# A change to a kernel

A Trainium2 kernel in Tile for eight cores. Each change is traced through the code before it is run; then its result is given, and at the end why.

## The inputs

From the reference program:

~~~python
kernel_name = 'mk_flamingo_gated_d1_seqx_r2_437b8b'
~~~

The reference program's inputs, by name, type and shape, before any split over the cores:

~~~text
x: bfloat16 [8, 1024, 512]
ctx_768: bfloat16 [8, 1024, 384]
g_xattn: bfloat16 [1]
g_ffn: bfloat16 [1]
L0_xattn_Wq: bfloat16 [512, 512]
L0_xattn_Wk: bfloat16 [384, 512]
L0_xattn_Wv: bfloat16 [384, 512]
L0_xattn_Wo: bfloat16 [512, 512]
L0_xattn_bo: bfloat16 [512]
L0_ffn_Wq: bfloat16 [512, 512]
L0_ffn_bq: bfloat16 [512]
L0_ffn_Wk: bfloat16 [512, 512]
L0_ffn_bk: bfloat16 [512]
L0_ffn_Wv: bfloat16 [512, 512]
L0_ffn_bv: bfloat16 [512]
L0_ffn_Wp: bfloat16 [512, 512]
L0_ffn_bp: bfloat16 [512]
L0_ffn_Wr: bfloat16 [15, 512]
L0_ffn_br: bfloat16 [15]
L0_ffn_Ws: bfloat16 [2, 512]
L0_ffn_bs: bfloat16 [2]
L0_ffn_temperature: bfloat16 [16, 1, 1]
L0_ffn_query_embedding: bfloat16 [16, 1, 32]
~~~

## The kernel

This version passes the check below.

~~~python
from concourse import bass, mybir
from concourse.masks import make_identity
BF = mybir.dt.bfloat16
F32 = mybir.dt.float32
I32 = mybir.dt.int32
AF = mybir.ActivationFunctionType
ALU = mybir.AluOpType
AX = mybir.AxisListType
GROUPS = [list(range(8))]
LN_EPS = 1e-5
F_SHIFT = -28.0
R_LO = 1e-30
R_HI = 1e25
def input_shard_spec():
    allc = ("core_a", "core_b", "hbm")
    return {"x": (allc, None, None), "ctx_768": (allc, None, None)}
def exact_path(tc, ins, out):
    nc = tc.nc
    V, S, T, G, SP = nc.vector, nc.scalar, nc.tensor, nc.gpsimd, nc.sync
    gd = nc.dram_tensor("gath_exact", [8, 128, 4096], BF)
    def bcast(ap, p=128):
        return ap.unsqueeze(0).to_broadcast([p] + list(ap.shape))
    with tc.sbuf_pool(name="ec", bufs=1) as ec, tc.sbuf_pool(name="ew", bufs=2) as ew, \
            tc.psum_pool(name="es", bufs=2) as es, tc.psum_pool(name="et", bufs=1) as et, \
            tc.psum_pool(name="em", bufs=2) as em:
        def load(nm, shape, src, tag=None):
            t = ec.tile(shape, BF, name=nm, tag=tag or nm)
            SP.dma_start(out=t[:], in_=src)
            return t
        def load_w(nm, a):
            return load("e_" + nm, [128, a, 512], ins[nm][:, :].rearrange("(a p) o -> p a o", p=128), tag=f"wl{a}")
        def load_b(nm, ap, n):
            return load("e_" + nm, [128, n], bcast(ap))
        x_sb = load("e_x", [128, 8, 512], ins["x"][0].rearrange("(t p) d -> p t d", p=128))
        c_sb = load("e_c", [128, 8, 384], ins["ctx_768"][0].rearrange("(t p) d -> p t d", p=128))
        ident = ec.tile([128, 128], BF, name="e_id")
        make_identity(nc, ident[:])
        nhalf = ec.tile([128, 16], F32, name="e_nh")
        V.memset(nhalf[:], -0.5)
        g2 = ec.tile([128, 2], BF, name="e_g2")
        SP.dma_start(out=g2[:, 0:1], in_=bcast(ins["g_xattn"][:]))
        SP.dma_start(out=g2[:, 1:2], in_=bcast(ins["g_ffn"][:]))
        tg = ec.tile([128, 2], F32, name="e_tg")
        S.activation(tg[:], g2[:], AF.Exp, scale=2.0)
        V.tensor_scalar(tg[:], tg[:], 1.0, None, op0=ALU.add)
        V.reciprocal(tg[:], tg[:])
        V.tensor_scalar(tg[:], tg[:], -2.0, 1.0, op0=ALU.mult, op1=ALU.add)
        tm = load_b("L0_ffn_temperature", ins["L0_ffn_temperature"][:, 0, 0], 16)
        sp = ec.tile([128, 16], F32, name="e_sp")
        V.scalar_tensor_tensor(sp[:], tm[:], -1.0, tm[:], op0=ALU.mult, op1=ALU.min)
        S.activation(sp[:], sp[:], AF.Exp)
        S.activation(sp[:], sp[:], AF.Ln, bias=1.0)
        V.scalar_tensor_tensor(sp[:], tm[:], 0.0, sp[:], op0=ALU.max, op1=ALU.add)
        V.tensor_scalar(sp[:], sp[:], 32.0 ** -0.5, None, op0=ALU.mult)
        def tpose(dst, srcs, p=128):
            pt = et.tile([128, 8, 128], BF, name="e_tp")
            for i, s in enumerate(srcs):
                T.transpose(pt[:, i, 0:p], s, ident[0:p, 0:p])
            V.tensor_copy(dst, pt[:, 0:len(srcs), 0:p])
        def rows_T(dst, src, n):
            for t in range(8):
                tpose(dst[:, :, t * 128:(t + 1) * 128], [src[:, t, i * 128:(i + 1) * 128] for i in range(n)])
        def norm_T(dst, src):
            for t in range(8):
                st = ew.tile([128, 6], F32, name="e_st")
                mv = ew.tile([128, 2], F32, name="e_mv")
                V.bn_stats(st[:], src[:, t, :])
                V.bn_aggr(mv[:], st[:])
                rs = ew.tile([128, 1], F32, name="e_rs")
                G.tensor_scalar(rs[:], mv[:, 1:2], 1.0, LN_EPS, op0=ALU.mult, op1=ALU.add)
                G.tensor_tensor(rs[:], rs[:], nhalf[:, 0:1], op=ALU.pow)
                xn = ew.tile([128, 512], BF, name="e_xn")
                V.tensor_scalar(xn[:], src[:, t, :], mv[:, 0:1], rs[:], op0=ALU.subtract, op1=ALU.mult)
                tpose(dst[:, :, t * 128:(t + 1) * 128], [xn[:, i * 128:(i + 1) * 128] for i in range(4)])
        def cols(dst, w, n, src):
            for ct in range(4):
                for c in range(2):
                    p = em.tile([128, 512], F32, name="e_pj")
                    for i in range(n):
                        T.matmul(p[:], w[:, i, ct * 128:(ct + 1) * 128], src[:, i, c * 512:(c + 1) * 512],
                                 start=i == 0, stop=i == n - 1)
                    V.tensor_copy(dst[:, ct, c * 512:(c + 1) * 512], p[:])
        def rows(src, w, n, evac):
            for t in range(8):
                p = em.tile([128, 512], F32, name="e_pj")
                for i in range(n):
                    T.matmul(p[:], src[:, i, t * 128:(t + 1) * 128], w[:, i, :], start=i == 0, stop=i == n - 1)
                evac(t, p)
        def attend(dst, qT, kT, v, nh, hd, scale):
            for t in range(8):
                for h in range(nh):
                    r0, ct = (h * hd) % 128, (h * hd) // 128
                    s = es.tile([128, 1024], F32, name="e_s")
                    for c in range(2):
                        T.matmul(s[:, c * 512:(c + 1) * 512], qT[r0:r0 + hd, ct, t * 128:(t + 1) * 128],
                                 kT[r0:r0 + hd, ct, c * 512:(c + 1) * 512], start=True, stop=True)
                    nb = ew.tile([128, 1], F32, name="e_nb")
                    V.tensor_reduce(nb[:], s[:], axis=AX.X, op=ALU.max)
                    V.tensor_scalar(nb[:], nb[:], -scale, None, op0=ALU.mult)
                    p = ew.tile([128, 1024], BF, name="e_p")
                    sm = ew.tile([128, 1], F32, name="e_sm")
                    S.activation(p[:], s[:], AF.Exp, bias=nb[:], scale=scale, accum_out=sm[:])
                    V.reciprocal(sm[:], sm[:])
                    pT = ew.tile([128, 8, 128], BF, name="e_pT")
                    tpose(pT[:], [p[:, k * 128:(k + 1) * 128] for k in range(8)])
                    o = em.tile([128, 512], F32, name="e_pj")
                    for k in range(8):
                        T.matmul(o[:, 0:hd], pT[:, k, :], v[:, k, h * hd:(h + 1) * hd], start=k == 0, stop=k == 7)
                    V.tensor_scalar(dst[:, t, h * hd:(h + 1) * hd], o[:, 0:hd], sm[:], None, op0=ALU.mult)
        cT = ec.tile([128, 3, 1024], BF, name="e_cT")
        xT = ec.tile([128, 4, 1024], BF, name="e_xT")
        qT = ec.tile([128, 4, 1024], BF, name="e_qT")
        kT = ec.tile([128, 4, 1024], BF, name="e_kT")
        v = ec.tile([128, 8, 512], BF, name="e_v")
        o = ec.tile([128, 8, 512], BF, name="e_o")
        x2 = ec.tile([128, 8, 512], F32, name="e_x2")
        rows_T(cT, c_sb, 3)
        norm_T(xT, x_sb)
        cols(qT, load_w("L0_xattn_Wq", 4), 4, xT)
        cols(kT, load_w("L0_xattn_Wk", 3), 3, cT)
        rows(cT, load_w("L0_xattn_Wv", 3), 3, lambda t, p: V.tensor_copy(v[:, t, :], p[:]))
        attend(o, qT, kT, v, 8, 64, 64 ** -0.5)
        rows_T(xT, o, 4)
        bo = load_b("L0_xattn_bo", ins["L0_xattn_bo"][:], 512)
        def add_x(t, p):
            V.tensor_tensor(x2[:, t, :], p[:], bo[:], op=ALU.add)
            V.scalar_tensor_tensor(x2[:, t, :], x2[:, t, :], tg[:, 0:1], x_sb[:, t, :], op0=ALU.mult, op1=ALU.add)
        rows(xT, load_w("L0_xattn_Wo", 4), 4, add_x)
        norm_T(xT, x2)
        def load_wT(nm):
            w = load_w(nm, 4)
            wT = ec.tile([128, 4, 512], BF, name="e_wT", tag="wT")
            for it in range(4):
                tpose(wT[:, it, :].rearrange("p (a o) -> p a o", a=4), [w[:, a, it * 128:(it + 1) * 128] for a in range(4)])
            return wT
        bias = {n: load_b(f"L0_ffn_{n}", ins[f"L0_ffn_{n}"][:], 512) for n in ("bq", "bk", "bv", "bp")}
        qe = load_b("L0_ffn_query_embedding", ins["L0_ffn_query_embedding"][:, 0, :].flatten(), 512)
        def heads(ap):
            return ap.rearrange("p (h d) -> p h d", d=32)
        def q_row(t, p):
            q = ew.tile([128, 512], F32, name="e_q")
            V.tensor_tensor(q[:], p[:], bias["bq"][:], op=ALU.add)
            sq = ew.tile([128, 512], F32, name="e_sq")
            V.tensor_tensor(sq[:], q[:], q[:], op=ALU.mult)
            n = ew.tile([128, 16], F32, name="e_n")
            V.tensor_reduce(n[:], heads(sq[:]), axis=AX.X, op=ALU.add)
            G.tensor_tensor(n[:], n[:], nhalf[:], op=ALU.pow)
            V.tensor_tensor(heads(q[:]), heads(q[:]), n[:].unsqueeze(2).to_broadcast([128, 16, 32]), op=ALU.mult)
            V.tensor_tensor(o[:, t, :], q[:], qe[:], op=ALU.add)
        rows(xT, load_wT("L0_ffn_Wq"), 4, q_row)
        rows_T(qT, o, 4)
        def k_row(t, p):
            q = ew.tile([128, 512], F32, name="e_q")
            V.tensor_tensor(q[:], p[:], bias["bk"][:], op=ALU.add)
            V.tensor_tensor(heads(o[:, t, :]), heads(q[:]), sp[:].unsqueeze(2).to_broadcast([128, 16, 32]), op=ALU.mult)
        rows(xT, load_wT("L0_ffn_Wk"), 4, k_row)
        rows_T(kT, o, 4)
        rows(xT, load_wT("L0_ffn_Wv"), 4, lambda t, p: V.tensor_tensor(v[:, t, :], p[:], bias["bv"][:], op=ALU.add))
        attend(o, qT, kT, v, 16, 32, 1.0)
        rows_T(xT, o, 4)
        wrs = ec.tile([17, 512], BF, name="e_wrs")
        SP.dma_start(out=wrs[0:15, :], in_=ins["L0_ffn_Wr"][:, :])
        SP.dma_start(out=wrs[15:17, :], in_=ins["L0_ffn_Ws"][:, :])
        brs = ec.tile([128, 17], BF, name="e_brs")
        SP.dma_start(out=brs[:, 0:15], in_=bcast(ins["L0_ffn_br"][:]))
        SP.dma_start(out=brs[:, 15:17], in_=bcast(ins["L0_ffn_bs"][:]))
        wrsT = ec.tile([128, 4, 17], BF, name="e_wrsT")
        tpose(wrsT[:], [wrs[:, i * 128:(i + 1) * 128] for i in range(4)], 17)
        g = ec.tile([128, 8], F32, name="e_g")
        def gate(t, p):
            l = ew.tile([128, 17], F32, name="e_l")
            V.tensor_tensor(l[:], p[:, 0:17], brs[:], op=ALU.add)
            m8 = ew.tile([128, 8], F32, name="e_m8")
            V.max(m8[:], l[:, 0:15])
            m2 = ew.tile([128, 1], F32, name="e_m2")
            V.tensor_reduce(m2[:], l[:, 15:17], axis=AX.X, op=ALU.max)
            e = ew.tile([128, 20], F32, name="e_e")
            V.tensor_scalar(e[:, 0:15], l[:, 0:15], m8[:, 0:1], None, op0=ALU.subtract)
            V.tensor_scalar(e[:, 15:18], m8[:, 0:3], m8[:, 0:1], None, op0=ALU.subtract)
            V.tensor_scalar(e[:, 18:20], l[:, 15:17], m2[:], None, op0=ALU.subtract)
            S.activation(e[:], e[:], AF.Exp)
            sm = ew.tile([128, 3], F32, name="e_s3")
            V.tensor_reduce(sm[:, 0:1], e[:, 0:15], axis=AX.X, op=ALU.add)
            V.tensor_reduce(sm[:, 1:2], e[:, 18:20], axis=AX.X, op=ALU.add)
            V.tensor_reduce(sm[:, 2:3], e[:, 15:18], axis=AX.X, op=ALU.add)
            V.reciprocal(sm[:, 0:2], sm[:, 0:2])
            sw = ew.tile([128, 2], F32, name="e_sw")
            V.tensor_scalar(sw[:], e[:, 18:20], sm[:, 1:2], None, op0=ALU.mult)
            a = ew.tile([128, 2], F32, name="e_a")
            V.tensor_tensor(a[:, 0:1], sm[:, 2:3], sm[:, 0:1], op=ALU.mult)
            V.scalar_tensor_tensor(a[:, 0:1], a[:, 0:1], 3.0, sw[:, 1:2], op0=ALU.mult, op1=ALU.mult)
            V.tensor_reduce(a[:, 1:2], sw[:], axis=AX.X, op=ALU.add)
            V.scalar_tensor_tensor(a[:, 0:1], a[:, 1:2], sw[:, 0:1], a[:, 0:1], op0=ALU.mult, op1=ALU.add)
            V.tensor_scalar(g[:, t:t + 1], a[:, 0:1], 2.0, None, op0=ALU.mult)
        for t in range(8):
            p = em.tile([128, 512], F32, name="e_pj")
            for i in range(4):
                T.matmul(p[:, 0:17], xT[:, i, t * 128:(t + 1) * 128], wrsT[:, i, :], start=i == 0, stop=i == 3)
            gate(t, p)
        def fin(t, p):
            q = ew.tile([128, 512], F32, name="e_q")
            V.scalar_tensor_tensor(q[:], p[:], g[:, t:t + 1], bias["bp"][:], op0=ALU.mult, op1=ALU.add)
            V.scalar_tensor_tensor(o[:, t, :], q[:], tg[:, 1:2], x2[:, t, :], op0=ALU.mult, op1=ALU.add)
        rows(xT, load_wT("L0_ffn_Wp"), 4, fin)
        with tc.collective(replica_groups=GROUPS, shared_outs=[gd[:, :, :]], sems=1) as cc:
            (recv,) = cc.sems
            inc = cc.remote_dma_broadcast_einops(gd[:, :, :], o[:].rearrange("p t c -> p (t c)"),
                                                 remote_sem=recv, repeat="R p f -> S R p f")
            cc.wait_inc(recv, inc, acquire=[gd[:, :, :]])
        for r in range(8):
            SP.dma_start(out=out[r, :, :].rearrange("(t p) d -> p t d", p=128),
                         in_=gd[r, :, :].rearrange("p (t d) -> p t d", d=512))
def kernel(tc, ins, outs):
    nc = tc.nc
    out = outs[0]
    with tc.sbuf_pool(name="fl", bufs=1) as fl:
        bad = main_path(tc, ins, out, fl)
    with tc.If(bad != 0):
        exact_path(tc, ins, out)
def main_path(tc, ins, out, fl):
    nc = tc.nc
    V, S, T, G, SP = nc.vector, nc.scalar, nc.tensor, nc.gpsimd, nc.sync
    x_d = ins["x"][0]
    c_d = ins["ctx_768"][0]
    from contextlib import ExitStack
    with ExitStack() as es:
        cst = es.enter_context(tc.sbuf_pool(name="cst", bufs=1))
        wk = es.enter_context(tc.sbuf_pool(name="wk", bufs=2))
        pp = es.enter_context(tc.sbuf_pool(name="pp", bufs=14))
        ps = es.enter_context(tc.psum_pool(name="ps", bufs=1))
        ring = {"s": [0, 2], "av": [6], "mm": [7, 5, 4]}
        turn = {"s": 0, "av": 0, "mm": 0}
        def bank(kind, shape, dt):
            r = ring[kind]
            b = r[turn[kind] % len(r)]
            turn[kind] += 1
            n = "x".join(str(v) for v in shape[1:]) + ("b" if dt == BF else "")
            nm = f"{kind}{b}_{n}"
            return ps.tile(shape, dt, name=nm, tag=nm, offset=b * 2048)
        x_sb = cst.tile([128, 8, 512], BF, name="x_sb", tag="G0")
        x2 = cst.tile([128, 8, 512], F32, name="x2")
        cT = cst.tile([128, 3, 1024], BF, name="cT", tag="Y")
        xnT = cst.tile([128, 8, 4, 128], BF, name="xnT", tag="G1")
        wq = cst.tile([128, 4, 512], BF, name="wq", tag="B")
        wkk = cst.tile([128, 3, 512], BF, name="wkk")
        wv = cst.tile([128, 3, 512], BF, name="wv")
        wo = cst.tile([128, 4, 512], BF, name="wo")
        qT = cst.tile([128, 4, 1024], BF, name="qT", tag="G2")
        kT = cst.tile([128, 4, 1024], BF, name="kT", tag="G3")
        vx = cst.tile([128, 8, 8, 66], BF, name="vx")
        fkT = cst.tile([128, 4, 1024], BF, name="fkT")
        vf = cst.tile([128, 8, 16, 34], BF, name="vf")
        wT = [cst.tile([128, 4, 512], BF, name=f"wT{i}") for i in range(4)]
        wrsT = cst.tile([128, 4, 17], BF, name="wrsT")
        wrs = cst.tile([17, 512], BF, name="wrs")
        ident = cst.tile([128, 128], BF, name="ident")
        ones = cst.tile([128, 128], BF, name="ones")
        bo_b = cst.tile([128, 512], BF, name="bo_b")
        bq_b = cst.tile([128, 512], BF, name="bq_b")
        bv_b = cst.tile([128, 512], BF, name="bv_b")
        bp_b = cst.tile([128, 512], BF, name="bp_b")
        qe_b = cst.tile([128, 512], BF, name="qe_b")
        brs_b = cst.tile([128, 17], BF, name="brs_b")
        bk_c = cst.tile([128, 4], BF, name="bk_c")
        bk_f = cst.tile([128, 4], F32, name="bk_f")
        tm_r = cst.tile([128, 16], BF, name="tm_r")
        spk = cst.tile([128, 4], F32, name="spk")
        sp1 = cst.tile([128, 16], F32, name="sp1")
        bps = cst.tile([128, 512], F32, name="bps")
        bos = cst.tile([128, 512], F32, name="bos")
        g2 = cst.tile([128, 2], BF, name="g2")
        tg = cst.tile([128, 2], F32, name="tg")
        eps = cst.tile([128, 1], F32, name="eps")
        rr = cst.tile([128, 192], F32, name="rr")
        rx = rr[:, 0:64].rearrange("p (c a q h) -> p c a q h", c=4, a=4, q=2)
        rf = rr[:, 64:192].rearrange("p (c a q h) -> p c a q h", c=4, a=4, q=2)
        def bcast(ap, p=128):
            return ap.unsqueeze(0).to_broadcast([p] + list(ap.shape))
        SP.dma_start(out=x_sb[:, 0, :], in_=x_d[0:128, :])
        S.dma_start(out=x_sb[:, 1, :], in_=x_d[128:256, :])
        G.dma_start(out=tm_r[:], in_=bcast(ins["L0_ffn_temperature"][:, 0, 0]))
        G.dma_start(out=g2[:, 0:1], in_=bcast(ins["g_xattn"][:]))
        G.dma_start(out=g2[:, 1:2], in_=bcast(ins["g_ffn"][:]))
        wk_d = ins["L0_xattn_Wk"][:, :].rearrange("(a p) o -> p a o", p=128)
        wq_d = ins["L0_xattn_Wq"][:, :].rearrange("(a p) o -> p a o", p=128)
        S.dma_start(out=wkk[:, :, 0:128], in_=wk_d[:, :, 0:128])
        S.dma_start(out=wq[:, :, 0:128], in_=wq_d[:, :, 0:128])
        for lo, hi in ((0, 256), (256, 512), (512, 1024)):
            SP.dma_start_transpose(out=cT[:, :, lo:hi], in_=c_d[lo:hi, :])
        S.dma_start(out=wkk[:, :, 128:512], in_=wk_d[:, :, 128:512])
        S.dma_start(out=wq[:, :, 128:512], in_=wq_d[:, :, 128:512])
        SP.dma_start(out=wv[:], in_=ins["L0_xattn_Wv"][:, :].rearrange("(a p) o -> p a o", p=128))
        SP.dma_start(out=x_sb[:, 2:4, :], in_=x_d[256:512, :].rearrange("(t p) c -> p t c", p=128))
        SP.dma_start(out=x_sb[:, 4:8, :], in_=x_d[512:1024, :].rearrange("(t p) c -> p t c", p=128))
        for i, nm in ((0, "Wk"), (2, "Wq"), (1, "Wv"), (3, "Wp")):
            SP.dma_start_transpose(out=wT[i][:], in_=ins["L0_ffn_" + nm][:, :])
        SP.dma_start(out=wo[:], in_=ins["L0_xattn_Wo"][:, :].rearrange("(a p) o -> p a o", p=128))
        SP.dma_start(out=bo_b[:], in_=bcast(ins["L0_xattn_bo"][:]))
        with nc.allow_non_contiguous_dma(reason="tiny per-partition parameters"):
            SP.dma_start(out=bk_c[:], in_=ins["L0_ffn_bk"][:].rearrange("(t p) -> p t", p=128))
        SP.dma_start(out=bp_b[:], in_=bcast(ins["L0_ffn_bp"][:]))
        SP.dma_start(out=bq_b[:], in_=bcast(ins["L0_ffn_bq"][:]))
        SP.dma_start(out=qe_b[:], in_=bcast(ins["L0_ffn_query_embedding"][:, 0, :].flatten()))
        SP.dma_start(out=bv_b[:], in_=bcast(ins["L0_ffn_bv"][:]))
        SP.dma_start(out=wrs[0:15, :], in_=ins["L0_ffn_Wr"][:, :])
        SP.dma_start(out=wrs[15:17, :], in_=ins["L0_ffn_Ws"][:, :])
        SP.dma_start(out=brs_b[:, 0:15], in_=bcast(ins["L0_ffn_br"][:]))
        SP.dma_start(out=brs_b[:, 15:17], in_=bcast(ins["L0_ffn_bs"][:]))
        make_identity(nc, ident[:])
        V.memset(eps[:], LN_EPS)
        V.memset(ones[:], 1.0)
        junk = wk.tile([128, 512], BF, name="junk", tag="osf")
        V.memset(junk[:], 0.0)
        G.memset(vx[:, :, :, 64:65], 1.0)
        G.memset(vf[:, :, :, 32:33], 1.0)
        def transpose(dst, srcs, eng=None):
            n = len(srcs)
            p = bank("mm", [128, 8, 128], BF)
            for i, v in enumerate(srcs):
                T.transpose(p[:, i, :], v, ident[:])
            src = p[:, 0:n, :]
            if len(dst.shape) == 4:
                src = src.rearrange("p (a b) c -> p a b c", a=dst.shape[1])
            (S.copy if eng is S else V.tensor_copy)(dst, src)
        xn = {}
        def ln_a(src, c, i, key):
            if i == 0:
                xn[(key, c)] = (wk.tile([128, 2, 2], F32, name="mv", bufs=4), wk.tile([128, 2], F32, name="rs", bufs=4))
            mv, rs = xn[(key, c)]
            st = wk.tile([128, 6], F32, name="st", bufs=4)
            V.bn_stats(st[:], src[:, 2 * c + i, :])
            V.bn_aggr(mv[:, i, :], st[:])
        def ln_rs(c, key):
            mv, rs = xn[(key, c)]
            S.activation(rs[:], mv[:, :, 1], AF.Ln, bias=eps[:])
            S.activation(rs[:], rs[:], AF.Exp, scale=-0.5)
        def ln_b(src, c, key):
            mv, rs = xn.pop((key, c))
            v = xn[(key, c)] = wk.tile([128, 2, 512], BF, name="xn")
            for i in range(2):
                V.tensor_scalar(v[:, i, :], src[:, 2 * c + i, :], mv[:, i, 0:1], rs[:, i:i + 1], op0=ALU.subtract,
                                op1=ALU.mult)
        def crossbar(dst, src, c):
            SP.dma_start_transpose(out=dst[:, 2 * c:2 * c + 2].rearrange("p i k q -> p (i k) q"),
                                   in_=src[:].rearrange("p i c -> p (i c)"))
        def x_lna(c):
            ln_a(x_sb, c, 0, "x")
            ln_a(x_sb, c, 1, "x")
        def x_lnb(c):
            ln_b(x_sb, c, "x")
        def x_lnc(c):
            crossbar(xnT, xn.pop(("x", c)), c)
        def x_lnc0(i, eng=None):
            transpose(xnT[:, i], [xn[("x", 0)][:, i, k * 128:(k + 1) * 128] for k in range(4)], eng)
        def x_res(t):
            G.tensor_tensor(x2[:, t, :], x_sb[:, t, :], bos[:], op=ALU.add)
        def x_q(ct0, n, c, eng=None):
            p = bank("mm", [128, 2, 256], F32)
            for j in range(n):
                ct = ct0 + j
                for i in range(4):
                    T.matmul(p[:, j, :].rearrange("p (a b) -> p a b", a=2), wq[:, i, ct * 128:(ct + 1) * 128],
                             xnT[:, 2 * c:2 * c + 2, i, :],
                             start=i == 0, stop=i == 3, skip_group_check=True)
            (S.copy if eng is S else V.tensor_copy)(qT[:, ct0:ct0 + n, c * 256:(c + 1) * 256], p[:, 0:n, :])
        def x_k(ct, c, eng=None):
            p = bank("mm", [128, 512], F32)
            for i in range(3):
                T.matmul(p[:], wkk[:, i, ct * 128:(ct + 1) * 128], cT[:, i, c * 512:(c + 1) * 512],
                         start=i == 0, stop=i == 2)
            (S.copy if eng is S else V.tensor_copy)(kT[:, ct, c * 512:(c + 1) * 512], p[:])
        def x_k2(ct, c, eng=None):
            p = bank("mm", [128, 256], F32)
            for i in range(3):
                T.matmul(p[:], wkk[:, i, ct * 128:(ct + 1) * 128], cT[:, i, c * 256:(c + 1) * 256],
                         start=i == 0, stop=i == 2)
            (S.copy if eng is S else V.tensor_copy)(kT[:, ct, c * 256:(c + 1) * 256], p[:])
        def x_v(t, eng=None):
            p = bank("mm", [128, 512], F32)
            for i in range(3):
                T.matmul(p[:], cT[:, i, t * 128:(t + 1) * 128], wv[:, i, :], start=i == 0, stop=i == 2)
            (S.copy if eng is S else V.tensor_copy)(vx[:, t, :, 0:64], p[:].rearrange("p (h d) -> p h d", d=64))
        def wrs_transpose():
            p = bank("mm", [128, 4, 18], BF)
            for i in range(4):
                T.transpose(p[:, i, 0:17], wrs[:, i * 128:(i + 1) * 128], ident[0:17, 0:17])
            V.tensor_copy(wrsT[:], p[:, :, 0:17])
        P = {}
        acc = {}
        row0 = [0, 256, 512, 768, 896]
        ntile = [2, 2, 2, 1, 1]
        osb = {}
        late = {}
        def x_s(c, pr, kp):
            s = bank("s", [128, 2, 2, 256], F32)
            for k in range(2):
                for j in range(2):
                    kt = 2 * kp + k
                    T.matmul(s[:, j, k, :], kT[64 * j:64 * j + 64, pr, kt * 128:(kt + 1) * 128],
                             qT[64 * j:64 * j + 64, pr, c * 256:(c + 1) * 256],
                             start=True, stop=True, skip_group_check=True)
            p = pp.tile([128, 2, 2, 256], BF, name="p", tag="p")
            S.activation(p[:], s[:], AF.Exp, scale=64 ** -0.5)
            P[("x", c, pr, kp)] = p
        def x_av(c, pr, kp):
            p = P.pop(("x", c, pr, kp))
            if kp == 0:
                acc["x"] = bank("av", [128, 2, 2, 65], F32)
                if pr == 0:
                    osb[("x", c)] = wk.tile([128, 2, 512], BF, name="osx")
            a = acc["x"]
            for k in range(2):
                for j in range(2):
                    for q in range(2):
                        T.matmul(a[:, q, j, :], p[:, j, k, q * 128:(q + 1) * 128], vx[:, 2 * kp + k, 2 * pr + j, 0:65],
                                 start=kp == 0 and k == 0 and j == 0 and q == 0, stop=kp == 3 and k == 1,
                                 skip_group_check=True)
            if kp == 3:
                r = rx[:, c, pr]
                V.reciprocal(r, a[:, :, :, 64])
                V.tensor_tensor(osb[("x", c)][:, :, pr * 128:(pr + 1) * 128].rearrange("p q (h d) -> p q h d", d=64),
                                a[:, :, :, 0:64], r.unsqueeze(3).to_broadcast([128, 2, 2, 64]), op=ALU.mult)
        def f_s(c, Q, kp, us):
            n = ntile[c]
            nk = 4 // n
            ss = {u: bank("s", [128, 2, nk, n * 128], F32) for u in us}
            for k in range(nk):
                for u in us:
                    for h in range(2):
                        j, kt = 2 * u + h, nk * kp + k
                        T.matmul(ss[u][:, h, k, :].rearrange("p (a b) -> p a b", a=n),
                                 fkT[32 * j:32 * j + 32, Q, kt * 128:(kt + 1) * 128],
                                 late["fqT"][32 * j:32 * j + 32, row0[c] // 128:row0[c] // 128 + n, Q, :],
                                 start=True, stop=True, skip_group_check=True, tile_position=(32 * j, 0))
            for u in us:
                p = pp.tile([128, 2, nk, n * 128], BF, name="p", tag="p")
                S.activation(p[:], ss[u][:], AF.Exp, bias=F_SHIFT)
                P[("f", c, Q, kp, u)] = p
        def f_av(c, Q, kp, u):
            split = c < 2
            n = ntile[c]
            nk = 4 // n
            end = kp == 8 // nk - 1
            p = P.pop(("f", c, Q, kp, u))
            first, last = split or kp == 0, split or end
            if first and u == 0:
                acc["f"] = bank("av", [128, n, 4, 33], F32)
                if Q == 0 and kp == 0:
                    osb[("f", c)] = wk.tile([128, n, 512], BF, name=f"osf{n}", tag="osf")
                    if c == 0:
                        late["part"] = cst.tile([128, 2, 4, 264], F32, name="part")
            a = acc["f"]
            for k in range(nk):
                for j in range(2):
                    for q in range(n):
                        T.matmul(a[:, q, 2 * u + j, :], p[:, j, k, q * 128:(q + 1) * 128],
                                 vf[:, nk * kp + k, 4 * Q + 2 * u + j, 0:33],
                                 start=first and u == 0 and k == 0 and j == 0 and q == 0,
                                 stop=last and k == nk - 1, skip_group_check=True)
            if last and u == 1:
                src = a[:]
                if split:
                    pv = late["part"][:, c, Q].rearrange("p (q h d) -> p q h d", q=2, h=4)
                    if kp == 0:
                        V.tensor_copy(pv, a[:])
                    else:
                        V.tensor_tensor(pv, pv, a[:], op=ALU.add)
                    src = pv
                if end:
                    r = rf[:, c, Q] if c < 3 else rf[:, 3, Q, c - 3:c - 2]
                    V.reciprocal(r, src[:, :, :, 32])
                    V.tensor_tensor(osb[("f", c)][:, :, Q * 128:(Q + 1) * 128].rearrange("p q (h d) -> p q h d", d=32),
                                    src[:, :, :, 0:32], r.unsqueeze(3).to_broadcast([128, n, 4, 32]), op=ALU.mult)
        oT = {}
        def xp1(c, eng=None):
            o = osb[("x", c)]
            oT[c] = wk.tile([128, 2, 4, 128], BF, name="oT")
            crossbar(oT[c], o, 0)
        def xp2(t):
            p = bank("mm", [128, 512], F32)
            o = oT[t // 2]
            for i in range(4):
                T.matmul(p[:], o[:, t % 2, i, :], wo[:, i, :], start=i == 0, stop=i == 3)
            V.scalar_tensor_tensor(x2[:, t, :], p[:], tg[:, 0:1], x2[:, t, :], op0=ALU.mult, op1=ALU.add)
            ln_a(x2, t // 2, t % 2, "y")
        def y_lnb(c):
            ln_b(x2, c, "y")
        def xp3(c, eng=None):
            if c == 0:
                late["ynT"] = cst.tile([128, 8, 4, 128], BF, name="ynT", tag="Y")
            crossbar(late["ynT"], xn.pop(("y", c)), c)
        def x_bp(t):
            G.tensor_tensor(x2[:, t, :], x2[:, t, :], bps[:], op=ALU.add)
        def f_k(cp, c):
            p = bank("mm", [128, 2, 256], F32)
            for j in range(2):
                ct = 2 * cp + j
                for i in range(4):
                    T.matmul(p[:, j, :].rearrange("p (a b) -> p a b", a=2), wT[0][:, i, ct * 128:(ct + 1) * 128],
                             late["ynT"][:, 2 * c:2 * c + 2, i, :],
                             start=i == 0, stop=i == 3, skip_group_check=True)
            for j in range(2):
                ct = 2 * cp + j
                V.tensor_scalar(fkT[:, ct, c * 256:(c + 1) * 256], p[:, j, :], bk_f[:, ct:ct + 1], spk[:, ct:ct + 1],
                                op0=ALU.add, op1=ALU.mult)
        def f_v(t):
            p = bank("mm", [128, 512], F32)
            for i in range(4):
                T.matmul(p[:], late["ynT"][:, t, i, :], wT[1][:, i, :], start=i == 0, stop=i == 3)
            V.tensor_tensor(vf[:, t, :, 0:32], p[:].rearrange("p (h d) -> p h d", d=32),
                            bv_b[:].rearrange("p (h d) -> p h d", d=32), op=ALU.add)
        qrow = {}
        def f_q1(t):
            c, i = t // 2, t % 2
            if i == 0:
                qrow[c] = [wk.tile([128, 2, 512], F32, name="qr", bufs=1), wk.tile([128, 32], F32, name="qs")]
            qr, qs = qrow[c]
            p = bank("mm", [128, 512], F32)
            for k in range(4):
                T.matmul(p[:], late["ynT"][:, t, k, :], wT[2][:, k, :], start=k == 0, stop=k == 3)
            V.tensor_tensor(qr[:, i, :], p[:], bq_b[:], op=ALU.add)
            sq = wk.tile([128, 512], F32, name="sq", bufs=3)
            G.tensor_tensor(sq[:], qr[:, i, :], qr[:, i, :], op=ALU.mult)
            qrow[(c, i, "sq")] = sq
        def f_q1b(t):
            c, i = t // 2, t % 2
            qs, sq = qrow[c][1], qrow.pop((c, i, "sq"))
            V.tensor_reduce(qs[:, i * 16:(i + 1) * 16], sq[:].rearrange("p (h d) -> p h d", d=32), axis=AX.X, op=ALU.add)
        def f_qrs(c):
            qs = qrow[c][1]
            S.activation(qs[:], qs[:], AF.Ln)
            S.activation(qs[:], qs[:], AF.Exp, scale=-0.5)
        def f_q2(c):
            qr, y = qrow[c]
            qb = qrow[(c, "qb")] = wk.tile([128, 2, 512], BF, name="qb")
            for i in range(2):
                E = V if i == 1 else G
                m = wk.tile([128, 512], F32, name="sq", bufs=3)
                E.tensor_tensor(m[:].rearrange("p (h d) -> p h d", d=32), qr[:, i, :].rearrange("p (h d) -> p h d", d=32),
                                y[:, i * 16:(i + 1) * 16].unsqueeze(2).to_broadcast([128, 16, 32]), op=ALU.mult)
                E.tensor_tensor(qb[:, i, :], m[:], qe_b[:], op=ALU.add)
        def f_q3(c, eng=None):
            qb = qrow.pop((c, "qb"))
            if c == 0:
                late["fqT"] = cst.tile([128, 8, 4, 128], BF, name="fqT")
            crossbar(late["fqT"], qb, c)
        hT = {}
        def fp0(c, Q, n):
            if Q == 0:
                hT[c] = wk.tile([128, ntile[c], 4, 128], BF, name=f"hT{ntile[c]}", tag="hT")
            transpose(hT[c][:, :, Q:Q + n, :],
                      [osb[("f", c)][:, i, (Q + k) * 128:(Q + k + 1) * 128] for i in range(ntile[c]) for k in range(n)])
        gt = {}
        def fp1(c):
            n = ntile[c]
            lg = bank("mm", [128, 2, 17], F32)[:, 0:n]
            for i in range(n):
                for k in range(4):
                    T.matmul(lg[:, i, :], hT[c][:, i, k, :], wrsT[:, k, :], start=i == 0 and k == 0, stop=k == 3,
                             skip_group_check=True)
            ls = wk.tile([128, 2, 17], F32, name="ls")[:, 0:n]
            V.tensor_tensor(ls, lg, brs_b[:].unsqueeze(1).to_broadcast([128, n, 17]), op=ALU.add)
            e = wk.tile([128, 2, 20], F32, name="e")[:, 0:n]
            m8 = wk.tile([128, 2, 8], F32, name="m8")[:, 0:n]
            m2 = wk.tile([128, 2], F32, name="m2")[:, 0:n]
            for i in range(n):
                V.max(m8[:, i, :], ls[:, i, 0:15])
            V.tensor_tensor(m2, ls[:, :, 15], ls[:, :, 16], op=ALU.max)
            V.tensor_tensor(e[:, :, 0:15], ls[:, :, 0:15], m8[:, :, 0:1].to_broadcast([128, n, 15]), op=ALU.subtract)
            V.tensor_tensor(e[:, :, 15:18], m8[:, :, 0:3], m8[:, :, 0:1].to_broadcast([128, n, 3]), op=ALU.subtract)
            V.tensor_tensor(e[:, :, 18:20], ls[:, :, 15:17], m2.unsqueeze(2).to_broadcast([128, n, 2]), op=ALU.subtract)
            gt[c] = e
        def fp1e(c):
            S.activation(gt[c], gt[c], AF.Exp)
        def fp2(c):
            n = ntile[c]
            e = gt[c]
            sm = wk.tile([128, 2, 3], F32, name="sm")[:, 0:n]
            V.tensor_reduce(sm[:, :, 0], e[:, :, 0:15], axis=AX.X, op=ALU.add)
            V.tensor_reduce(sm[:, :, 1], e[:, :, 18:20], axis=AX.X, op=ALU.add)
            V.tensor_reduce(sm[:, :, 2], e[:, :, 15:18], axis=AX.X, op=ALU.add)
            rc = wk.tile([128, 2, 2], F32, name="rc")[:, 0:n]
            V.reciprocal(rc, sm[:, :, 0:2])
            sw = wk.tile([128, 2, 2], F32, name="sw")[:, 0:n]
            g = wk.tile([128, 2], F32, name="g")[:, 0:n]
            gs = wk.tile([128, 2], F32, name="gs")[:, 0:n]
            E = V
            E.tensor_tensor(g, sm[:, :, 2], rc[:, :, 0], op=ALU.mult)
            E.tensor_tensor(sw, e[:, :, 18:20], rc[:, :, 1:2].to_broadcast([128, n, 2]), op=ALU.mult)
            E.tensor_scalar(g, g, 3.0, None, op0=ALU.mult)
            E.tensor_tensor(gs, sw[:, :, 0], sw[:, :, 1], op=ALU.add)
            E.tensor_tensor(g, g, sw[:, :, 1], op=ALU.mult)
            E.tensor_tensor(gs, gs, sw[:, :, 0], op=ALU.mult)
            E.tensor_tensor(g, g, gs, op=ALU.add)
            E.tensor_scalar(g, g, 2.0, tg[:, 1:2], op0=ALU.mult, op1=ALU.mult)
            gt[c] = g
            gt[("res", c)] = wk.tile([128, n, 512], BF, name=f"res{n}", tag="res")
        wp = {}
        def fp3(c, i, ks=range(4)):
            if 0 in ks:
                wp[c] = bank("mm", [128, 512], F32)
            p = wp[c]
            for k in ks:
                T.matmul(p[:], hT[c][:, i, k, :], wT[3][:, k, :], start=k == 0, stop=k == 3)
            if 3 not in ks:
                return
            V.scalar_tensor_tensor(gt[("res", c)][:, i, :], p[:], gt[c][:, i:i + 1], x2[:, row0[c] // 128 + i, :],
                                   op0=ALU.mult, op1=ALU.add)
        def send(c, i):
            t = row0[c] // 128 + i
            gd = cst.tile([128, 8, 512], BF, name=f"gd{t}", tag=f"G{t % 4}")
            with tc.collective(replica_groups=GROUPS, shared_outs=[gd[:]], sems=1) as cc:
                (recv,) = cc.sems
                inc = cc.remote_dma_broadcast_einops(gd[:], gt[("res", c)][:, i, :], remote_sem=recv,
                                                     repeat="R p f -> S p R f")
                cc.wait_inc(recv, inc, acquire=[gd[:]])
            SP.dma_start(out=out[:, t * 128:(t + 1) * 128, :].rearrange("r p d -> p r d"), in_=gd[:])
        cnt = fl.tile([128, 3], F32, name="cnt")
        cntb = fl.tile([128, 1], BF, name="cntb")
        okm = fl.tile([128, 192], BF, name="okm")
        flag = fl.tile([128, 1], I32, name="flag")
        flags = fl.tile([128, 8, 1], I32, name="flags")
        fsum = fl.tile([128, 1], I32, name="fsum")
        def in_range(lo, hi, k):
            V.tensor_scalar(okm[:, lo:hi], rr[:, lo:hi], R_LO, None, op0=ALU.is_ge)
            V.scalar_tensor_tensor(okm[:, lo:hi], rr[:, lo:hi], R_HI, okm[:, lo:hi], op0=ALU.is_le, op1=ALU.mult)
            V.tensor_reduce(cnt[:, k:k + 1], okm[:, lo:hi], axis=AX.X, op=ALU.add)
        def share_flag():
            V.tensor_tensor(cntb[:], cnt[:, 0:1], cnt[:, 1:2], op=ALU.add)
            p = bank("mm", [128, 1], F32)
            T.matmul(p[:], ones[:], cntb[:], start=True, stop=True)
            V.tensor_scalar(flag[:], p[:], float(128 * 192) - 0.5, None, op0=ALU.is_lt)
            with tc.collective(replica_groups=GROUPS, shared_outs=[flags[:]], sems=1) as cc:
                (recv,) = cc.sems
                inc = cc.remote_dma_broadcast_einops(flags[:], flag[:], remote_sem=recv, repeat="R p f -> S p R f")
                cc.wait_inc(recv, inc, acquire=[flags[:]])
        def params():
            V.scalar_tensor_tensor(sp1[:], tm_r[:], -1.0, tm_r[:], op0=ALU.mult, op1=ALU.min)
            S.activation(sp1[:], sp1[:], AF.Exp)
            S.activation(sp1[:], sp1[:], AF.Ln, bias=1.0)
            S.activation(tg[:], g2[:], AF.Exp, scale=2.0)
        def params2():
            V.scalar_tensor_tensor(sp1[:], tm_r[:], 0.0, sp1[:], op0=ALU.max, op1=ALU.add)
            for g in range(4):
                V.tensor_scalar(spk[32 * g:32 * g + 32, :],
                                sp1[32 * g:32 * g + 32, :].rearrange("p (t g) -> p t g", g=4)[:, :, g],
                                32.0 ** -0.5, None, op0=ALU.mult)
            V.tensor_copy(bk_f[:], bk_c[:])
        def params3():
            V.tensor_scalar(tg[:], tg[:], 1.0, None, op0=ALU.add)
            V.reciprocal(tg[:], tg[:])
            V.tensor_scalar(tg[:], tg[:], -2.0, 1.0, op0=ALU.mult, op1=ALU.add)
        def scaled_biases():
            V.tensor_scalar(bos[:], bo_b[:], tg[:, 0:1], None, op0=ALU.mult)
            V.tensor_scalar(bps[:], bp_b[:], tg[:, 1:2], None, op0=ALU.mult)
        xs = [(c, pr, kp) for c in range(4) for pr in range(4) for kp in range(4)]
        fu = [(c, Q, kp, u) for c, kps in ((0, (0,)), (0, (1,)), (1, (0,)), (1, (1,)))
              for kp in kps for Q in range(4) for u in range(2)]
        units = [("x",) + v for v in xs[:40]]
        for i in range(6):
            units += [("x",) + v for v in xs[40 + 4 * i:44 + 4 * i]] + [("f",) + v for v in fu[4 * i:4 * i + 4]]
        units += [("f",) + v for v in fu[24:]]
        pairs = [units[i:i + 2] for i in range(0, 96, 2)]
        NA, NB = 16, 48
        quads = [(c, Q, kp) for kp in (2, 3) for c in range(2) for Q in range(4)]
        quads += [(c, Q, kp) for c in (2,) for Q in range(4) for kp in range(4)]
        quads += [(c, Q, kp) for c in (3, 4) for Q in range(4) for kp in range(2)]
        pairs += [[("f",) + v + (u,) for u in range(2)] for v in quads]
        bg = {}
        pre = {}
        def at(i, *tasks):
            bg.setdefault(i, []).extend(tasks)
        at(0, (x_q, 1, 1, 0, S), (x_k2, 0, 2), (x_k2, 0, 3), (x_k, 1, 0, S))
        at(1, (x_k, 1, 1, S), (x_lna, 1), (x_v, 0), (x_q, 2, 2, 0), (x_v, 1))
        at(2, (x_k, 2, 0, S), (ln_rs, 1, "x"), (x_v, 2, S), (x_k, 2, 1), (x_v, 3))
        at(3, (x_v, 4, S), (x_k, 3, 0), (x_lnb, 1), (x_lnc, 1), (x_v, 5), (x_lna, 2))
        at(4, (x_k, 3, 1, S), (ln_rs, 2, "x"), (x_v, 6), (x_v, 7), (params2,), (params3,))
        at(5, (x_lnb, 2), (x_lnc, 2), (x_lna, 3), (scaled_biases,))
        at(6, (x_q, 0, 2, 1), (ln_rs, 3, "x")); at(7, (x_lnb, 3), (x_lnc, 3))
        at(9, (x_q, 2, 2, 1)); at(13, (x_q, 0, 2, 2)); at(17, (x_q, 2, 2, 2))
        at(22, (x_q, 0, 2, 3)); at(31, (x_q, 2, 2, 3))
        for t in range(8):
            at(6 + t // 2, (x_res, t))
        at(44, (wrs_transpose,))
        def post_x(c, rs, *b):
            (pre if rs >= NA else bg).setdefault(rs, []).append((ln_rs, c, "y"))
            for n, task in zip(b, ((xp1, c), (xp2, 2 * c), (xp2, 2 * c + 1), (y_lnb, c), (xp3, c), (f_k, 0, c), (f_k, 1, c),
                                   (f_v, 2 * c), (f_v, 2 * c + 1), (x_bp, 2 * c), (x_bp, 2 * c + 1))):
                at(n, task)
        def q_tasks(c, rs, *b):
            pre.setdefault(rs, []).append((f_qrs, c))
            for n, task in zip(b, ((f_q1, 2 * c), (f_q1, 2 * c + 1), (f_q1b, 2 * c), (f_q1b, 2 * c + 1), (f_q2, c), (f_q3, c))):
                at(n, task)
        post_x(0, 11, 8, 10, 10, 12, 12, 14, 16, 20, 21, 22, 23)
        q_tasks(0, 16, 14, 14, 15, 15, 17, 17)
        post_x(1, 20, 16, 18, 19, 21, 21, 23, 24, 25, 26, 36, 37)
        q_tasks(1, 30, 27, 28, 28, 29, 31, 31)
        post_x(2, 31, 26, 29, 30, 32, 32, 34, 35, 36, 37, 43, 44)
        q_tasks(2, 41, 38, 39, 39, 40, 42, 42)
        post_x(3, 46, 42, 44, 45, 47, 47, 49, 50, 51, 52, 64, 65)
        q_tasks(3, 56, 53, 54, 54, 55, 57, 57)
        C = NB
        def post_f(c, *b):
            for n, task in zip(b, ((fp0, c, 0, 2), (fp0, c, 2, 2), (fp1, c), (fp1e, c), (fp2, c), (fp3, c, 0), (send, c, 0),
                                   (fp3, c, 1), (send, c, 1))):
                at(C + n, task)
        post_f(0, 12, 14, 17, 17, 19, 21, 21, 22, 22)
        post_f(1, 16, 18, 20, 20, 22, 25, 25, 26, 26)
        post_f(2, 27, 34, 35, 35, 37, 39, 39, 40, 40)
        post_f(3, 38, 41, 42, 42, 43, 44, 44)
        at(C + 41, (in_range, 0, 160, 0)); at(C + 47, (fp0, 4, 0, 3))
        EP = mybir.EngineType
        with tc.manual_schedule(engines={EP.PE, EP.Activation, EP.DVE, EP.Pool}):
            warm = bank("av", [128, 512], F32)
            def keep_warm(n):
                for _ in range(n):
                    T.matmul(warm[:], ones[:], junk[:], start=True, stop=True)
            keep_warm(7)
            S.preload_act_table_set("natural_log_exp_and_others")
            x_lna(0)
            ln_rs(0, "x")
            x_lnb(0)
            params()
            x_k2(0, 0)
            keep_warm(1)
            x_lnc0(0)
            x_lnc0(1)
            keep_warm(2)
            x_q(0, 1, 0)
            keep_warm(2)
            x_s(*pairs[0][0][1:])
            x_k2(0, 1)
            x_s(*pairs[0][1][1:])
            def score(pair):
                if pair[0][0] == "x":
                    for un in pair:
                        x_s(*un[1:])
                else:
                    f_s(*pair[0][1:4], (0, 1))
            pend = []
            def do_avs(n):
                for _ in range(n):
                    un = pend.pop(0)
                    (x_av if un[0] == "x" else f_av)(*un[1:])
            for i, pair in enumerate(pairs):
                pend += pair
                tasks = bg.get(i, [])
                if i < NA:
                    if i >= 5:
                        do_avs(min(4, len(pend) - 2))
                    for fn, *a in tasks:
                        fn(*a)
                    if i == NA - 1:
                        ring.update(s=[0, 2, 4], mm=[7])
                        turn["s"] = 0
                    score(pairs[i + 1])
                    continue
                for fn, *a in pre.get(i, []):
                    fn(*a)
                if i + 1 < len(pairs):
                    score(pairs[i + 1])
                for fn, *a in tasks[:1]:
                    fn(*a)
                do_avs(len(pend) - 2)
                for fn, *a in tasks[1:]:
                    fn(*a)
            ring.update(mm=[7, 0, 1, 2, 3])
            fp3(4, 0, (0, 1, 2))
            do_avs(2)
            fp0(4, 3, 1)
            fp1(4)
            fp1e(4)
            in_range(160, 192, 1)
            share_flag()
            fp2(4)
            fp3(4, 0, (3,))
            V.tensor_reduce(fsum[:], flags[:, :, 0], axis=AX.X, op=ALU.max)
            send(4, 0)
        bad = nc.values_load(fsum[0:1, 0:1], min_val=0, max_val=1)
    return bad
~~~

## The check

Each version is built for the chip and then run in the instruction-level simulator with its race detector on. The run must end, and the outputs must be finite and agree with the reference within bounds. A version can fail by a data race, a semaphore race, a deadlock, NaN or inf, wrong values, a read of memory that it has not written, or a refusal by the build. The simulator fills memory that was never written with NaN and refuses most reads of bytes that still belong to an earlier tile. Tile gives a tile its slot at its first write; tiles of one tag take their slots in the order in which the code first writes them, while other ready work may be reordered; a deadlock over slots is found when the kernel is built.

## Change 1, to the kernel above

~~~diff
--- before.py
+++ after.py
@@ -226,7 +226,7 @@
     with ExitStack() as es:
         cst = es.enter_context(tc.sbuf_pool(name="cst", bufs=1))
         wk = es.enter_context(tc.sbuf_pool(name="wk", bufs=2))
-        pp = es.enter_context(tc.sbuf_pool(name="pp", bufs=14))
+        pp = es.enter_context(tc.sbuf_pool(name="pp", bufs=12))
         ps = es.enter_context(tc.psum_pool(name="ps", bufs=1))
         ring = {"s": [0, 2], "av": [6], "mm": [7, 5, 4]}
         turn = {"s": 0, "av": 0, "mm": 0}
@@ -436,19 +436,24 @@
                 p = pp.tile([128, 2, nk, n * 128], BF, name="p", tag="p")
                 S.activation(p[:], ss[u][:], AF.Exp, bias=F_SHIFT)
                 P[("f", c, Q, kp, u)] = p
+        visits = {(c, Q): [[0, 1]] for c in (3, 4) for Q in range(4)}
+        for Q in range(4):
+            visits[(0, Q)] = [[0], [1], [2], [3]]
+            visits[(1, Q)] = [[0, 1], [2], [3]]
+            visits[(2, Q)] = ([[0, 1, 2], [3]], [[0, 1, 2], [3]], [[0, 1], [2, 3]], [[0, 1, 2, 3]])[Q]
         def f_av(c, Q, kp, u):
-            split = c < 2
             n = ntile[c]
             nk = 4 // n
-            end = kp == 8 // nk - 1
+            vs = visits[(c, Q)]
+            vi = [kp in v for v in vs].index(True)
+            first, last, end = kp == vs[vi][0], kp == vs[vi][-1], vi == len(vs) - 1
             p = P.pop(("f", c, Q, kp, u))
-            first, last = split or kp == 0, split or end
             if first and u == 0:
                 acc["f"] = bank("av", [128, n, 4, 33], F32)
-                if Q == 0 and kp == 0:
+                if ("f", c) not in osb:
                     osb[("f", c)] = wk.tile([128, n, 512], BF, name=f"osf{n}", tag="osf")
                     if c == 0:
-                        late["part"] = cst.tile([128, 2, 4, 264], F32, name="part")
+                        late["part"] = cst.tile([128, 11, 264], F32, name="part")
             a = acc["f"]
             for k in range(nk):
                 for j in range(2):
@@ -459,9 +464,9 @@
                                  stop=last and k == nk - 1, skip_group_check=True)
             if last and u == 1:
                 src = a[:]
-                if split:
-                    pv = late["part"][:, c, Q].rearrange("p (q h d) -> p q h d", q=2, h=4)
-                    if kp == 0:
+                if len(vs) > 1:
+                    pv = late["part"][:, 4 * c + Q].rearrange("p (q h d) -> p q h d", q=2, h=4)
+                    if vi == 0:
                         V.tensor_copy(pv, a[:])
                     else:
                         V.tensor_tensor(pv, pv, a[:], op=ALU.add)
@@ -654,18 +659,18 @@
             V.tensor_scalar(bos[:], bo_b[:], tg[:, 0:1], None, op0=ALU.mult)
             V.tensor_scalar(bps[:], bp_b[:], tg[:, 1:2], None, op0=ALU.mult)
         xs = [(c, pr, kp) for c in range(4) for pr in range(4) for kp in range(4)]
-        fu = [(c, Q, kp, u) for c, kps in ((0, (0,)), (0, (1,)), (1, (0,)), (1, (1,)))
-              for kp in kps for Q in range(4) for u in range(2)]
-        units = [("x",) + v for v in xs[:40]]
-        for i in range(6):
-            units += [("x",) + v for v in xs[40 + 4 * i:44 + 4 * i]] + [("f",) + v for v in fu[4 * i:4 * i + 4]]
-        units += [("f",) + v for v in fu[24:]]
-        pairs = [units[i:i + 2] for i in range(0, 96, 2)]
+        fq = [(0, Q, 0) for Q in range(4)] + [(0, Q, 1) for Q in range(4)] + [(1, Q, kp) for Q in range(4) for kp in (0, 1)]
+        fq += [(c, Q, 2) for c in (0, 1) for Q in range(4)] + [(2, Q, kp) for Q in (0, 1) for kp in (0, 1, 2)]
+        fq += [(2, 2, 0), (2, 2, 1)] + [(c, Q, 3) for c in (0, 1) for Q in range(4)] + [(2, 0, 3), (2, 1, 3), (2, 2, 2), (2, 2, 3)]
+        fq += [(2, 3, kp) for kp in range(4)] + [(c, Q, kp) for c in (3, 4) for Q in range(4) for kp in range(2)]
+        xp = [[("x",) + v for v in xs[i:i + 2]] for i in range(0, 64, 2)]
+        fp = [[("f",) + v + (u,) for u in range(2)] for v in fq]
+        pairs, xp, fp = xp[:20] + fp[:2] + xp[20:22] + fp[2:4] + xp[22:24], xp[24:], fp[4:]
+        for i in range(4):
+            pairs += fp[:4] + xp[:2]
+            xp, fp = xp[2:], fp[4:]
+        pairs += fp
         NA, NB = 16, 48
-        quads = [(c, Q, kp) for kp in (2, 3) for c in range(2) for Q in range(4)]
-        quads += [(c, Q, kp) for c in (2,) for Q in range(4) for kp in range(4)]
-        quads += [(c, Q, kp) for c in (3, 4) for Q in range(4) for kp in range(2)]
-        pairs += [[("f",) + v + (u,) for u in range(2)] for v in quads]
         bg = {}
         pre = {}
         def at(i, *tasks):
@@ -678,7 +683,7 @@
         at(5, (x_lnb, 2), (x_lnc, 2), (x_lna, 3), (scaled_biases,))
         at(6, (x_q, 0, 2, 1), (ln_rs, 3, "x")); at(7, (x_lnb, 3), (x_lnc, 3))
         at(9, (x_q, 2, 2, 1)); at(13, (x_q, 0, 2, 2)); at(17, (x_q, 2, 2, 2))
-        at(22, (x_q, 0, 2, 3)); at(31, (x_q, 2, 2, 3))
+        at(29, (x_q, 0, 2, 3)); at(40, (x_q, 2, 2, 3))
         for t in range(8):
             at(6 + t // 2, (x_res, t))
         at(44, (wrs_transpose,))
@@ -691,22 +696,22 @@
             pre.setdefault(rs, []).append((f_qrs, c))
             for n, task in zip(b, ((f_q1, 2 * c), (f_q1, 2 * c + 1), (f_q1b, 2 * c), (f_q1b, 2 * c + 1), (f_q2, c), (f_q3, c))):
                 at(n, task)
-        post_x(0, 11, 8, 10, 10, 12, 12, 14, 16, 20, 21, 22, 23)
-        q_tasks(0, 16, 14, 14, 15, 15, 17, 17)
-        post_x(1, 20, 16, 18, 19, 21, 21, 23, 24, 25, 26, 36, 37)
-        q_tasks(1, 30, 27, 28, 28, 29, 31, 31)
-        post_x(2, 31, 26, 29, 30, 32, 32, 34, 35, 36, 37, 43, 44)
-        q_tasks(2, 41, 38, 39, 39, 40, 42, 42)
-        post_x(3, 46, 42, 44, 45, 47, 47, 49, 50, 51, 52, 64, 65)
-        q_tasks(3, 56, 53, 54, 54, 55, 57, 57)
+        post_x(0, 11, 8, 10, 10, 12, 12, 14, 18, 19, 20, 22, 24)
+        q_tasks(0, 16, 14, 15, 15, 16, 17, 17)
+        post_x(1, 20, 16, 18, 19, 21, 21, 25, 26, 27, 28, 32, 34)
+        q_tasks(1, 26, 23, 24, 24, 25, 27, 27)
+        post_x(2, 32, 28, 30, 31, 33, 33, 35, 36, 37, 39, 47, 49)
+        q_tasks(2, 45, 42, 43, 43, 44, 46, 46)
+        post_x(3, 56, 52, 54, 55, 57, 57, 59, 60, 61, 62, 70, 72)
+        q_tasks(3, 66, 63, 64, 64, 65, 67, 67)
         C = NB
         def post_f(c, *b):
             for n, task in zip(b, ((fp0, c, 0, 2), (fp0, c, 2, 2), (fp1, c), (fp1e, c), (fp2, c), (fp3, c, 0), (send, c, 0),
                                    (fp3, c, 1), (send, c, 1))):
                 at(C + n, task)
-        post_f(0, 12, 14, 17, 17, 19, 21, 21, 22, 22)
-        post_f(1, 16, 18, 20, 20, 22, 25, 25, 26, 26)
-        post_f(2, 27, 34, 35, 35, 37, 39, 39, 40, 40)
+        post_f(0, 19, 21, 22, 22, 24, 25, 25, 26, 26)
+        post_f(1, 23, 25, 26, 26, 28, 29, 29, 30, 30)
+        post_f(2, 27, 33, 34, 34, 36, 37, 37, 38, 38)
         post_f(3, 38, 41, 42, 42, 43, 44, 44)
         at(C + 41, (in_range, 0, 160, 0)); at(C + 47, (fp0, 4, 0, 3))
         EP = mybir.EngineType
~~~

### Trace

1. Hunks in order.
- `pp` bufs goes 14 to 12 (tag "p", 2048 bytes per slot).
- `visits` replaces `split` in `f_av`, so PSUM accumulation on bank 6 spans several kp in one visit.
- `part` goes from [128,2,4,264] to [128,11,264], indexed `4 * c + Q`.
- `osb[("f", c)]` (tag "osf") is created on first absence from the dict.
- `pairs` is rebuilt from `xp` and `fq`.
- Two `x_q` tasks move to 29 and 40.
- `post_x`, `q_tasks` and `post_f` slot numbers move.

2. Space. `part` grows from 2·4·264·4 = 8448 to 11·264·4 = 11616 bytes, +3168 per partition. `pp` shrinks by 2·2048 = 4096. The net is 928 bytes less, so space is no issue.

3. Is 12 enough for "p"? For i < 5 no attention product is issued, and `score(pairs[i + 1])` runs each step. After i=4, pairs 0..5 are live, which is 12 tiles. At i=5 pend holds 12, `do_avs(min(4, 10))` frees 4, then 2 are added, giving 10. At i=6 the count falls again, and from i=16 on about 6 are live. The peak is exactly 12, which fits.

4. The pair order. `xp[:20]` is pairs 0–19; fq0,1 at 20,21; xp20,21 at 22,23; fq2,3 at 24,25; xp22,23 at 26,27; fq4–7 at 28–31; xp24,25 at 32,33; fq8–11 at 34–37; xp26,27 at 38,39; fq12–15 at 40–43; xp28,29 at 44,45; fq16–19 at 46–49; xp30,31 at 50,51; fq20 onward at index+32. `fq` holds 64 entries, so 96 pairs remain. For i ≥ 16, step i runs `pre[i]`, then the score of pair i+1, then `tasks[:1]`, then the products of pair i-1, then `tasks[1:]`.

5. Visits. (1,Q) kp 0,1 are adjacent in `fq`; (2,0) kp 0,1,2 are fq24–26; (2,2) kp 0,1 are fq30,31 and kp 2,3 are fq42,43; (2,3) is fq44–47. No other user of `acc["f"]` falls inside a visit, so `first`/`last` bracket each accumulation. `4 * c + Q` reaches 8,9,10 for c=2, Q=0..2; Q=3 has one visit and does not use `part`. Indices 0..10 fit 11 rows, and c=3,4 have one visit each.

6. Are keys ready? fq4 (kp 1) is pair 28, scored in step 27; `f_k(0,1)` is at 25 and `f_k(1,1)` at 26. fq16 (kp 2) is pair 46; `f_k` for chunk 2 is at 35,36. fq32 (kp 3) is pair 64; chunk 3 is at 59,60. These precede their reads. fq0 is scored in step 19, with chunk 0 keys at 14 and 18 and `f_q3(0)` at 17. The order holds as well.

7. The query normalisation, chunk 0: `q_tasks(0, 16, 14, 15, 15, 16, 17, 17)`. Zipped: `f_q1(0)` at 14, `f_q1(1)` at 15, `f_q1b(0)` at 15, `f_q1b(1)` at 16, `f_q2` and `f_q3` at 17. `f_qrs(0)` goes to `pre[16]`. Does `f_q1b(1)` come before it? Step 16 is not below `NA = 16`, so the loop takes `for fn, *a in pre.get(i, [])` first, and only later `tasks[:1]`. Hence `S.activation(qs[:], qs[:], AF.Ln)` reads all 32 columns of `qs` while only columns 0–15 are written, by `f_q1b(0)`. Columns 16–31 are written by `V.tensor_reduce(qs[:, i * 16:(i + 1) * 16], ...)` with i=1, later in the same step. This is the first `qs` tile, in its own tag, so nothing put data there earlier. The manual schedule covers Activation and DVE, so on each of them the printed order stands; and the read, traced first, cannot depend on a write issued after it. The read meets never-written bytes, which the simulator fills with NaN.

8. Consequence. `f_q1b(1)` then overwrites columns 16–31 with raw sums of squares, so `f_q2` would multiply tile 1 by the sum instead of its inverse root. The NaN is thereby covered, but the query rows of tile 1 would also be wrong.

9. The other `q_tasks`: chunk 1 has `f_q1b` at 24,25 and `pre[26]`; chunk 2 at 43,44 and 45; chunk 3 at 64,65 and 66. All precede their `f_qrs`. Only chunk 0 is off by one.

10. `xp1` against the last x product. Chunk 2 ends at xp23, pair 27, whose products run in step 28. `xp1(2)` is at 28, but `f_v(3)` was appended to `bg[28]` earlier by `post_x(1)`, so `xp1(2)` falls in `tasks[1:]`, after the products. Chunk 3 ends at xp31, pair 51, with products in step 52. `xp1(3)` is at 52, and no other call puts a task at 52: `post_x(2)` uses 47 and 49 last, `q_tasks(2)` 46, `post_f` starts at 67. So `xp1(3)` is `tasks[0]` and runs before `do_avs`. Its `crossbar` reads the whole `osx` tile before columns 384–511 are written by pr=3. With bufs=2 that slot held chunk 1's `osx`, so those bytes still belong to an earlier tile. This is a second fault of the same kind.

11. `post_f` and "osf": c=0 ends with fq35, pair 67, product in step 68; `fp0(0,2,2)` is at 69. c=1 ends in step 72, `fp0` at 73. c=2 first writes its tile in step 73, after c=0's last read at 69; it ends in step 80 and `fp0(2,2,2)` is at 81. These close.

12. Weighing. Space, pool depth, visits and readiness of keys hold. Two reads precede their writes in the fixed order: `f_qrs(0)` in step 16, then `xp1(3)` in step 52. The first is certain and earliest; its bytes were never written. The forecast is a failing check through a read of unwritten memory, with NaN on the way or wrong values as the next ways it could be reported.

Verdict before the run: it reads memory that it has not written, or goes out of bounds (chance of passing: 3 in 100).

### Result

The version read memory that it had not written, or went out of bounds.

~~~text
concourse.bass_interp.WorkerFailure: Worker process crashed during simulation: 1 (exit code 1), 2 (exit code 1), 3 (exit code 1), 4 (exit code 1), 5 (exit code 1), 6 (exit code 1), 7 (exit code 1), 8 (exit code 1)
Worker 1 raised RuntimeError: Attempt to read data for sbuf tensor qs_939 (id: 111) accessed memory that's partially uninitialized
(The other workers' errors are in this exception's `raised`, and on stderr.)
~~~

## Trying a fix

Step 7 found it: `qs_939` is chunk 0's `qs`, "partially uninitialized" because columns 16–31 are unwritten when `f_qrs(0)` in `pre[16]` reads all 32. That call must run in step 17. Step 10's fault, `xp1(3)` at 52, moves to 53.

~~~diff
--- before.py
+++ after.py
@@ -698,10 +698,10 @@
                 at(n, task)
         post_x(0, 11, 8, 10, 10, 12, 12, 14, 18, 19, 20, 22, 24)
-        q_tasks(0, 16, 14, 15, 15, 16, 17, 17)
+        q_tasks(0, 17, 14, 15, 15, 16, 17, 17)
         post_x(1, 20, 16, 18, 19, 21, 21, 25, 26, 27, 28, 32, 34)
         q_tasks(1, 26, 23, 24, 24, 25, 27, 27)
         post_x(2, 32, 28, 30, 31, 33, 33, 35, 36, 37, 39, 47, 49)
         q_tasks(2, 45, 42, 43, 43, 44, 46, 46)
-        post_x(3, 56, 52, 54, 55, 57, 57, 59, 60, 61, 62, 70, 72)
+        post_x(3, 56, 53, 54, 55, 57, 57, 59, 60, 61, 62, 70, 72)
         q_tasks(3, 66, 63, 64, 64, 65, 67, 67)
         C = NB
~~~

`f_qrs(0)` then follows `f_q1b(1)` and precedes `f_q2(0)` in step 17; the scores need it in step 19. Keeping `f_q1b(1)` at 16 leaves `xp1(1)` behind the products there. `xp1(3)` at 53 follows the products of step 52 and precedes `xp2(6)` at 54. No tile or space is added. The remaining risk is a hidden fault over slots or in the later sends, which the moved tasks do not suggest. Chance of passing: 90 in 100.

The patched version passed the check.

The run confirms that the two moves together pass; the `xp1(3)` hunk was not tested alone, nor was the patched version run on a chip. The patch cures the read and gives up one step of headroom for `f_qrs(0)` and `xp1(3)`. "That call must run in step 17" is too strong: both reductions in step 15 would also precede `pre[16]`. But `f_q1b(1)` would then no longer shield `xp1(1)` in step 16.

## Why change 1 failed

The rule comes from the stated check: every byte that `f_qrs` reads must have been written first, and from step 16 on the loop issues `pre[i]` before every task of `bg[i]`. The call before the change, `q_tasks(0, 16, 14, 14, 15, 15, 17, 17)`, put both reductions in step 15, ahead of `pre[16]`.

For the second fault, found in the code and not shown by a run, the rule is that for i ≥ 16 `tasks[0]` runs before the products of its step. Before the change the last products of chunk 3 also fell in the step of `xp1(3)`, 42, but `f_q2(2)` headed that step and left `xp1(3)` behind `do_avs`.

On a chip `main_path` would be harmed too, by the code's own order: `f_q1b(1)` leaves raw sums of squares in columns 16 to 31, and `f_q2` scales the second query tile by them. Whether `in_range` would then divert to `exact_path` is not run.

The trace in hindsight. The forecast was right. Step 7 decided it, by setting `pre[16]` against `f_q1b(1)` in `bg[16]`; the result bears it out, with `qs` named in the message. Recounted: the peak of 12 "p" tiles, the 928 bytes saved, the 96 pairs and the key steps all hold. Step 10's second fault stands in the code, but no run showed it; the patched version lacks it, since `xp1(3)` at 53 follows the products of pair 51. `xp1(1)` and `xp1(2)` are sound only because `f_q1b(1)` and `f_v(3)` head steps 16 and 28. The moved `x_q` tasks, listed in step 1, were never traced; steps 29 and 40 precede their scores in 31 and 43.

To carry over. When a change renumbers background tasks in a schedule that runs some tasks at the head of a step, check that every producer of a head task's input is issued before it, in an earlier step or ahead of it in the same one, and that a step's first task does not need the products issued after it.
